# A change to a kernel

A Trainium2 kernel in raw Bass. Each change is traced through the code before it is run; then its result is given, and at the end why.

## The inputs

From the reference program:

~~~python
kernel_name = 'mk_prb_d1_jaxref_r4_bb15a5'
~~~

The reference program's inputs, by name, type and shape:

~~~text
L0_attn_x: float32 [2, 2048, 256]
L0_attn_w_down_q: float32 [128, 256]
L0_attn_w_down_kv: float32 [128, 256]
L0_attn_w_up_q: float32 [1024, 128]
L0_attn_w_up_k: float32 [1024, 128]
L0_attn_w_up_v: float32 [1024, 128]
L0_attn_w_out: float32 [256, 1024]
L0_attn_ln_scale: float32 [256]
L0_attn_ln_bias: float32 [256]
L0_ffn_router_w: float32 [256, 16]
L0_ffn_w_gate_up: float32 [16, 256, 512]
L0_ffn_w_down: float32 [16, 256, 256]
~~~

## The kernel

This version passes the check below. Parts that the changes do not touch are left out, as marked.

~~~python
from contextlib import ExitStack
import concourse.bass as bass
import numpy as np
from concourse import mybir
ALU = mybir.AluOpType
ACT = mybir.ActivationFunctionType
AX = mybir.AxisListType
F32 = mybir.dt.float32
F32R = mybir.dt.float32r
U32 = mybir.dt.uint32
P = 128
B, S, D = 2, 2048, 256
H, DH = 16, 64
E, F = 16, 256
LATENT = 128
TOKENS = B * S
TILES = TOKENS // P
CH = 512
CT = CH // P
KD = D // P
KT = S // P
QC = S // CH
EPS = 1e-5
SCALE = 1.0 / 8.0
PAIRS = B * H // 2
CHOICES = 2
SLOT_TILES = 80
assert SLOT_TILES >= CHOICES * TOKENS // P + E - 1
def need(eng, semaphore, value):
    if isinstance(value, int) and value <= 0:
        return
    eng.wait_ge(semaphore, value)
def within(n, total):
    return not isinstance(n, int) or 0 <= n < total
class Memory:
    def __init__(self, nc, ctx):
        self.nc, self.ctx = nc, ctx
    def sb(self, name, shape, dtype=F32):
        return self.ctx.enter_context(self.nc.sbuf_tensor(name, shape, dtype))
    def bank(self, name):
        return self.ctx.enter_context(self.nc.psum_tensor(name, [P, CH], F32))
    def sem(self, name):
        return self.ctx.enter_context(self.nc.semaphore(name))
def phase_norm(nc, x, wdq, wdkv, wuv, router, ln_scale, ln_bias, identity, iota, earlier, iota_tiles,
               v_scratch, xn_scratch, acc_scratch, slot_rows, cT, slots, weights, tile_expert):
    chunks = TOKENS // CH
    with ExitStack() as ctx:
# ... lines 48 to 72 left out
        ident = m.sb("ident", [P, P])
# ... lines 74 to 81 left out
        both = m.sb("both", [P, TILES, E])
# ... lines 83 to 123 left out
        BOTH_SET = 9
        VN = 2 * CT
        def rolled(eng, chunk):
            for u in range(2):
                chunk(0, u)
            with eng.Fori(1, chunks // 2) as i:
                for u in range(2):
                    chunk(i, u)
# ... lines 132 to 143 left out
            def chunk(i, u):
                n = 2 * i + u
                need(sp, acc_set, n - 1)
                sp.dma_start(x_in[u][:, :, :], x_t[n]).then_inc(x_loaded[u], 16)
# ... lines 148 to 169 left out
        def _(dve):
            STEPS = 2 * (2 * CT + 1)
# ... lines 172 to 188 left out
            def chunk(i, u):
                n = 2 * i + u
                dve.wait_ge(x_loaded[u], 16 * (i + 1))
                need(dve, turned, 4 * (n - 1))
                need(dve, acc_set, n - 1)
                need(dve, kept[u], 64 * i)
                norm(i, u, 0, x_in[u], xn[u], norm1)
                dve.wait_ge(norm1, CT * (n + 1))
                norm(i, u, 1, xn[u], xn2[u], norm2)
                need(dve, latent, 2 * (n - 1))
                for k in range(KD):
                    dve.wait_ge(turned, 4 * n + 3 + k)
                    nc.vector.tensor_scalar(hT_c[u][:, k, :], t_bank[2 + k][:, :], scale_sb[:, k:k + 1],
                                            bias_sb[:, k:k + 1], ALU.mult, ALU.add).then_inc(evac_h, 1)
                need(dve, kept[u], 64 * i)
                for j in range(CT):
                    dve.wait_ge(v_done, VN * n + 2 * j + 2)
                    nc.vector.tensor_copy(v_c[u][:, H // 2:, j, :], v_bank[1][:, :].rearrange("p (h d) -> p h d", d=DH)).then_inc(v_out_v, 1)
                dve.wait_ge(routed, n + 1)
                nc.vector.tensor_copy(logits[:, bass.ds(CT * n, CT), :],
                                      c_bank[0][:, 0:CT * E].rearrange("p (j e) -> p j e", e=E)).then_inc(routed_out, 1)
# ... lines 210 to 269 left out
        def _(act):
            act.wait_ge(zeros_set, 1)
            for t in range(0, SLOT_TILES, 8):
                act.dma_start(slot_rows[P * t:P * (t + 8), :].rearrange("(p t) d -> p (t d)", p=P), zeros[:, :]).then_inc(cleared, 16)
            def chunk(i, u):
                n = 2 * i + u
                need(act, kept[u], 64 * i)
                need(act, routed, n - 1)
                for k in range(KD):
                    act.wait_ge(turned, 4 * n + 1 + k)
                    nc.scalar.activation(xnT_c[u][:, k, :], t_bank[k][:, :], ACT.Copy).then_inc(evac_x, 1)
                need(act, v_done, VN * (n - 1))
                for k in range(2):
                    act.wait_ge(latent, 2 * n + 1 + k)
                    nc.scalar.activation(c_c[u][:, k, :], c_bank[k][:, :], ACT.Copy).then_inc(latent_out, 1)
                for j in range(CT):
                    act.wait_ge(v_done, VN * n + 2 * j + 1)
                    nc.scalar.activation(v_c[u][:, 0:H // 2, j, :], v_bank[0][:, :].rearrange("p (h d) -> p h d", d=DH), ACT.Copy).then_inc(v_out_s, 1)
            rolled(act, chunk)
            act.wait_ge(gap_set, 1)
            nc.scalar.activation(ratio[:, :], gap[:, :], ACT.Exp).then_inc(ratio_set, 1)
            act.wait_ge(cleared, 16 * (SLOT_TILES // 8))
        @block.gpsimd
        def _(pool):
            def chunk(i, u):
                n = 2 * i + u
                for which in range(2):
                    pool.wait_ge(small, (4 * CT + 2) * n + (which + 1) * (2 * CT + 1))
                    nc.gpsimd.tensor_tensor(rstd[:, which, :], var_eps[:, which, :], minus_half[:, :], ALU.pow
                                            ).then_inc(rstd_set, 1)
                pool.wait_ge(norm1, CT * (n + 1))
                need(pool, kept[u], 64 * i)
                nc.gpsimd.tensor_tensor(res_c[u][:, :, :], x_in[u][:, :, :], xn[u][:, :, :],
                                        ALU.add).then_inc(acc_set, 1)
            nc.gpsimd.memset(zeros[:, :], 0.0).then_inc(zeros_set, 1)
            nc.gpsimd.memset(all_ones[:, :], 1.0).then_inc(half_set, 1)
            nc.gpsimd.memset(minus_half[:, :], -0.5).then_inc(half_set, 1)
            pool.wait_ge(half_set, 2)
            rolled(pool, chunk)
# ... lines 309 to 346 left out
def phase_experts(nc, w_gu, w_dn, w_qk, cos_t, sin_t, identity, xn_scratch, slot_rows, y_rows, qk_scratch,
                  cT, slots, tile_expert):
    PER = 16
    STEPS = PAIRS * 8
    FIRST = STEPS - SLOT_TILES
    assert FIRST % PER == 0 and SLOT_TILES % PER == 0
    with ExitStack() as ctx:
# ... lines 354 to 357 left out
        ident = m.sb("ident2", [P, P])
# ... lines 359 to 365 left out
        STAGES = 4
        stage = [m.sb(f"stage{n}", [P, D]) for n in range(STAGES)]
        rows = [m.sb(f"rows{u}", [P, D]) for u in range(2)]
# ... lines 369 to 402 left out
        def rolled(eng, step):
            def turn(i, tiles):
                for j in range(PER):
                    step(PER * i + j, i, j, tiles)
            turn(0, False)
            with eng.Fori(1, FIRST // PER) as i:
                turn(i, False)
            turn(FIRST // PER, True)
            with eng.Fori(FIRST // PER + 1, STEPS // PER - 1) as i:
                turn(i, True)
            turn(STEPS // PER - 1, True)
            for j in range(3):
                step(STEPS + j, STEPS // PER, j, True)
        def uses(i, j):
            return PER // 2 * i + j // 2 - FIRST // 2
        @block.sync
        def _(sp):
            def load_pair(pair, u):
                sp.dma_start(qk_sb[u][:, :, :], w_qk[pair % (H // 2)]).then_inc(w_in[u], 16)
            def load_rows(f, i, j):
                need(sp, xt_done, f - 1)
                sp.dma_start(rows[j % 2][:, :], slot_rows.rearrange("(t p) d -> t p d", p=P)[f]).then_inc(rows_in[j % 2], 16)
# ... lines 425 to 505 left out
        def _(act):
            act.dma_start(gu_sb[:, :, :, :], w_gu).then_inc(experts_in, 16)
            act.dma_start(dn_sb[:, :, :, :], w_dn).then_inc(experts_in, 16)
            def step(s, i, j, tiles):
                f = s - FIRST
                if within(s - 1, STEPS):
                    v = (j - 1) % 2
                    act.wait_ge(rot_done, s)
                    need(act, lo_done, s - 2)
                    need(act, stored[v], 32 * (8 * i + (j - 1) // 2))
                    nc.scalar.activation(hi[v][:, :], rot[v][:, :], ACT.Copy).then_inc(hi_done, 1)
                if tiles and within(f - 2, SLOT_TILES):
                    act.wait_ge(gt_done, f - 1)
                    need(act, y_done, f - 3)
                    nc.scalar.activation(gatedT[j % 2][:, :, :], gt_bank[:, 0:F].rearrange("p (k t) -> p k t", t=P), ACT.Copy).then_inc(gt_set, 1)
                if tiles and within(f - 1, SLOT_TILES):
                    act.wait_ge(g_done, f)
                    need(act, gated_set, f - 2)
                    nc.scalar.activation(silu[(j - 1) % 2][:, :], gu_bank[(j - 1) % 2][:, 0:F], ACT.Silu).then_inc(silu_done, 1)
            rolled(act, step)
# ... lines 526 to 561 left out
        def _(pool):
            def stage_in(t):
                if t >= STAGES:
                    pool.wait_ge(scattered[t % STAGES], 32 * (t // STAGES))
                pool.dma_start(stage[t % STAGES][:, :], xn_scratch.rearrange("n (j p) d -> (n j) p d", p=P)[t]).then_inc(staged[t % STAGES], 16)
            for t in range(STAGES - 1):
                stage_in(t)
            for t in range(TILES):
                if t + STAGES - 1 < TILES:
                    stage_in(t + STAGES - 1)
                pool.wait_ge(staged[t % STAGES], 16 * (t // STAGES + 1))
                for n in range(CHOICES):
                    nc.gpsimd.indirect_dma_start(slot_rows, bass.IndirectOffsetOnAxis(ap=slots[:, n, t:t + 1], axis=0),
                                                 stage[t % STAGES][:, :], None).then_inc(scattered[t % STAGES], 16)
def phase_attention(nc, identity, w_out, qk_scratch, v_scratch, acc_scratch, y_rows, slots, weights, out):
    HEADS = B * H
    CHUNKS = HEADS * QC
    ST = KT
    with ExitStack() as ctx:
        m = Memory(nc, ctx)
        q_hh = [m.sb(f"q_hh{u}", [P, S], F32R) for u in range(2)]
        q_lm = [m.sb(f"q_lm{u}", [DH + 1, S], F32R) for u in range(2)]
        k_hl = [m.sb(f"k_hl{u}", [P, S], F32R) for u in range(2)]
        k_h1 = [m.sb(f"k_h1{u}", [DH + 1, S], F32R) for u in range(2)]
        v_sb = [m.sb(f"v_sb{u}", [P, KT, DH]) for u in range(2)]
# ... lines 587 to 589 left out
        w_out_sb = m.sb("w_out_sb", [P, H, D])
        probs = [m.sb(f"probs{n}", [P, CH]) for n in range(8)]
        sums = [m.sb(f"sums{n}", [P, CH]) for n in range(2)]
        rsum = m.sb("rsum", [P, CH])
        normed = [m.sb(f"normed{n}", [P, CH]) for n in range(2)]
        maxes = [m.sb(f"maxes{n}", [P, CT, 4]) for n in range(2)]
        neg_max = [m.sb(f"neg_max{n}", [P, CT, DH + 1]) for n in range(2)]
        ident = m.sb("ident3", [P, P])
        ones_sb = m.sb("ones_sb", [P, P])
        s_bank = [m.bank(f"s_bank{n}") for n in range(2)]
        a_bank = [m.bank(f"a_bank{n}") for n in range(2)]
        o_bank = [m.bank(f"o_bank{n}") for n in range(2)]
        m_bank = [m.bank(f"m_bank{n}") for n in range(2)]
        consts_in = m.sem("consts_in")
        consts_set = m.sem("consts_set")
        head_in = [m.sem(f"head_in{u}") for u in range(2)]
        s_done = m.sem("s_done")
        exp_done = m.sem("exp_done")
        a_done = m.sem("a_done")
        max_done = m.sem("max_done")
        negmax_set = m.sem("negmax_set")
        row_done = m.sem("row_done")
        row_set = m.sem("row_set")
        pv_done = m.sem("pv_done")
        add_done = m.sem("add_done")
        l_done = m.sem("l_done")
        rsum_set = m.sem("rsum_set")
        norm_done = m.sem("norm_done")
        op_done = m.sem("op_done")
        acc_done3 = m.sem("acc_done3")
        out_done = m.sem("out_done")
        acc_in = m.sem("acc_in")
        slot_set = m.sem("slot_set")
        fetched = [m.sem(f"fetched{n}") for n in range(CHOICES)]
        passed3 = m.sem("passed3")
        mixed = m.sem("mixed")
        block = ctx.enter_context(nc.Block())
        def rolled(eng, chunk):
            def turn(i, cs):
                for c in cs:
                    chunk(8 * i + c, i, c)
            turn(-1, (6, 7))
            turn(0, range(8))
            with eng.Fori(1, CHUNKS // 8 - 1) as i:
                turn(i, range(8))
            turn(CHUNKS // 8 - 1, range(8))
            turn(CHUNKS // 8, (0, 1))
        @block.sync
        def _(sp):
            sp.dma_start(ident[:, :], identity).then_inc(consts_in, 16)
            for half in range(2):
                sp.dma_start(w_out_sb[DH * half:DH * (half + 1), :, :],
                             w_out.rearrange("(h d) n -> d h n", d=DH)).then_inc(consts_in, 16)
            def load(pair, u):
                rows = slice(DH * u, DH * (u + 1))
                src = qk_scratch[pair]
                for dst, kind in ((k_hl[u][0:DH, :], 2), (k_hl[u][DH:P, :], 3), (q_hh[u][0:DH, :], 0),
                                  (q_hh[u][DH:P, :], 0), (k_h1[u][0:DH, :], 2), (q_lm[u][0:DH, :], 1)):
                    sp.dma_start(dst.bitcast(F32), src[rows, kind, :]).then_inc(head_in[u], 16)
                b, pair_of_b = pair // (H // 2), pair % (H // 2)
                for c in range(QC):
                    sp.dma_start(v_sb[u][:, CT * c:CT * (c + 1), :],
                                 v_scratch[QC * b + c][:, bass.ds(2 * pair_of_b + u, 1), :, :].rearrange("p h j d -> p (h j) d")
                                 ).then_inc(head_in[u], 16)
            load(0, 0)
            sp.dma_start(acc[:, :, :], acc_scratch).then_inc(acc_in, 16)
            load(0, 1)
            with sp.Fori(1, PAIRS) as i:
                for u in range(2):
                    sp.wait_ge(pv_done, 16 * (2 * i + u - 1))
                    load(i, u)
            sp.wait_ge(acc_done3, 2 * CHUNKS)
            sp.wait_ge(mixed, CHUNKS // 2)
            sp.dma_start(out.rearrange("(t p) d -> p t d", p=P), acc[:, :, :]).then_inc(out_done, 16)
            sp.wait_ge(out_done, 16)
        @block.tensor
        def _(pe):
            pe.wait_ge(consts_in, 48)
            pe.wait_ge(consts_set, 7)
            def scores_T(k, i, c, kt):
                u, q = c // 4 % 2, CH * (c % 4)
                keys = slice(P * kt, P * (kt + 1))
                if kt == 0:
                    pe.wait_ge(head_in[u], 160 * (i + 1))
                    pe.wait_ge(row_set, k + 1)
                need(pe, exp_done, 16 * k + kt - 1)
                nc.tensor.matmul(s_bank[kt % 2][:, :], k_hl[u][:, keys], q_hh[u][:, q:q + CH], start=True, stop=False)
                nc.tensor.matmul(s_bank[kt % 2][:, :], k_h1[u][:, keys], q_lm[u][:, q:q + CH], start=False, stop=True
                                 ).then_inc(s_done, 1)
            def scores(k, i, c, n):
                i2, c = (i, c + 2) if c < 6 else (i + 1, c - 6)
                u, q = c // 4 % 2, CH * (c % 4) + P * (n // 4)
                if c % 4 == 0 and n == 0:
                    pe.wait_ge(head_in[u], 160 * (i2 + 1))
                need(pe, max_done, 16 * (k + 2) + n - 1)
                nc.tensor.matmul(a_bank[n % 2][:, :], q_hh[u][:, q:q + P], k_hl[u][:, CH * (n % 4):CH * (n % 4 + 1)],
                                 start=True, stop=True).then_inc(a_done, 1)
            def values(k, i, c, r):
                u = c // 4 % 2
                if r == 0:
                    need(pe, norm_done, k - 1)
                for t in range(4 * r, 4 * r + 4):
                    if t % 2 == 0:
                        pe.wait_ge(exp_done, 16 * k + t + 2)
                    half = t % 2
                    mm = nc.tensor.matmul(o_bank[c % 2][DH * half:DH * (half + 1), :], v_sb[u][:, t, :], probs[t % 8][:, :],
                                          start=(t < 2), stop=(t >= KT - 2))
                mm.then_inc(pv_done, 1)
            def output(k, i, c):
                i, c = (i, c) if c >= 0 else (i - 1, c + 8)
                head = (2 * i + c // 4) % H
                pe.wait_ge(norm_done, k + 1)
                need(pe, row_set, min(k + 3, CHUNKS) if isinstance(k, int) else k + 3)
                for half in range(2):
                    for t in range(2):
                        tile = slice(P * (2 * half + t), P * (2 * half + t + 1))
                        mm = nc.tensor.matmul(m_bank[half][:, D * t:D * (t + 1)], normed[c % 2][:, tile],
                                              w_out_sb[:, bass.ds(head, 1), :].rearrange("p h n -> p (h n)"), start=True, stop=True)
                    mm.then_inc(op_done, 1)
            def chunk(k, i, c):
                for r in range(4):
                    for t in range(4):
                        if within(k, CHUNKS):
                            scores_T(k, i, c, 4 * r + t)
                        if within(k + 2, CHUNKS):
                            scores(k, i, c, 4 * r + t)
                    if r == 0 and within(k - 1, CHUNKS):
                        values(k - 1, i, c - 1, 3)
                    if r > 0 and within(k, CHUNKS):
                        values(k, i, c, r - 1)
                    if r == 0 and within(k - 2, CHUNKS):
                        output(k - 2, i, c - 2)
                    if r == 2 and within(k + 1, CHUNKS):
                        pe.wait_ge(negmax_set, k + 2)
                        need(pe, acc_done3, 2 * (k - 2) + 1)
                        for t in range(CT):
                            mm = nc.tensor.transpose(m_bank[0][0:DH + 1, P * t:P * (t + 1)], neg_max[(c + 1) % 2][:, t, :], ident[:, :])
                        mm.then_inc(row_done, 1)
                    if r == 1 and within(k - 1, CHUNKS):
                        pe.wait_ge(add_done, 15 * k)
                        need(pe, acc_done3, 2 * (k - 2) + 2)
                        nc.tensor.matmul(m_bank[1][:, :], ones_sb[:, :], sums[(c - 1) % 2][:, :], start=True, stop=True
                                         ).then_inc(l_done, 1)
            rolled(pe, chunk)
        @block.scalar
        def _(act):
            def chunk(k, i, c):
                for t in range(ST):
                    if within(k, CHUNKS):
                        if t % 4 == 0:
                            need(act, pv_done, 4 * k + t // 4 - 1)
                        need(act, add_done, 15 * k + max(t - 8, 1) if t >= 8 else 15 * (k - 1) + t + 8)
                        act.wait_ge(s_done, 16 * k + t + 1)
                        nc.scalar.activation(probs[t % 8][:, :], s_bank[t % 2][:, :], ACT.Exp, scale=SCALE).then_inc(exp_done, 1)
                    if t == 11 and within(k + 1, CHUNKS):
                        c1 = (c + 1) % 8
                        act.wait_ge(row_done, k + 2)
                        nc.scalar.activation(q_lm[c1 // 4][DH:DH + 1, CH * (c1 % 4):CH * (c1 % 4 + 1)], m_bank[0][DH:DH + 1, :],
                                             ACT.Copy).then_inc(row_set, 1)
            rolled(act, chunk)
        @block.vector
        def _(dve):
            for n in range(2):
                nc.vector.memset(neg_max[n][:, :, :], 0.0).then_inc(consts_set, 1)
                nc.vector.memset(k_h1[n][DH:DH + 1, :].bitcast(F32), 1.0).then_inc(consts_set, 1)
                nc.vector.memset(q_lm[n][DH:DH + 1, :].bitcast(F32), 0.0).then_inc(consts_set, 1)
            nc.vector.memset(ones_sb[:, :], 1.0).then_inc(consts_set, 1)
            dve.wait_ge(consts_set, 7)
            dve.wait_ge(acc_in, 16)
            def add_output(k, i, c, half):
                i, c = (i, c - 2) if c >= 2 else (i - 1, c + 6)
                tile = TILES // B * (i // (PAIRS // B)) + CT * (c % 4) + 2 * half
                at = acc[:, bass.ds(tile, 2), :]
                dve.wait_ge(op_done, 2 * k + half + 1)
                need(dve, acc_done3, 2 * k + half - 7)
                need(dve, mixed, (8 * i + c + 2) // 2 if isinstance(k, int) else 4 * i + (c + 2) // 2)
                nc.vector.tensor_tensor(at, m_bank[half][:, :].rearrange("p (t n) -> p t n", n=D), at, ALU.add
                                        ).then_inc(acc_done3, 1)
            def chunk(k, i, c):
                for r in range(4):
                    for n in range(4 * r, 4 * r + 4):
                        if within(k + 2, CHUNKS):
                            dve.wait_ge(a_done, 16 * (k + 2) + n + 1)
                            nc.vector.tensor_reduce(maxes[c % 2][:, r, n % 4:n % 4 + 1], a_bank[n % 2][:, :], AX.X, ALU.max
                                                    ).then_inc(max_done, 1)
                        if r == 1 and n % 2 == 1 and within(k - 2, CHUNKS):
                            add_output(k - 2, i, c, n % 4 // 2)
                        if r >= 2 and n % 2 == 1 and within(k - 1, CHUNKS):
                            part = slice(P * ((n - 8) // 2), P * ((n - 8) // 2 + 1))
                            dve.wait_ge(l_done, k)
                            need(dve, norm_done, k - 1)
                            nc.vector.reciprocal(rsum[:, part], m_bank[1][:, part]).then_inc(rsum_set, 1)
                if c % 2 == 1 and within(k, CHUNKS):
                    n, tile = c // 2 % 2, 2 * i + c // 4
                    dve.wait_ge(fetched[n], 16 * (tile + 1))
                    need(dve, acc_done3, 2 * (k - 1))
                    need(dve, mixed, 4 * i + c // 2)
                    at = acc[:, bass.ds(tile, 1), :].rearrange("p t d -> p (t d)")
                    nc.vector.scalar_tensor_tensor(at, y_in[n][:, :], weights[:, n, bass.ds(tile, 1)], at, ALU.mult, ALU.add
                                                   ).then_inc(mixed, 1)
                if within(k + 2, CHUNKS):
                    dve.wait_ge(max_done, 16 * (k + 3))
                    need(dve, row_done, k + 1)
                    nc.vector.tensor_reduce(neg_max[c % 2][:, :, DH:DH + 1], maxes[c % 2][:, :, :], AX.X, ALU.max, negate=True
                                            ).then_inc(negmax_set, 1)
                if within(k - 1, CHUNKS):
                    dve.wait_ge(rsum_set, 4 * k)
                    dve.wait_ge(pv_done, 4 * k)
                    need(dve, op_done, 2 * (k - 2))
                    nc.vector.tensor_tensor(normed[(c - 1) % 2][:, :], o_bank[(c - 1) % 2][:, :], rsum[:, :], ALU.mult
                                            ).then_inc(norm_done, 1)
            rolled(dve, chunk)
        @block.gpsimd
        def _(pool):
            def chunk(k, i, c):
                if not within(k, CHUNKS):
                    return
                if c % 2 == 0:
                    n, tile = c // 2 % 2, 2 * i + c // 4
                    need(pool, mixed, 4 * i + c // 2 - 1)
                    need(pool, fetched[n], 16 * tile)
                    nc.gpsimd.tensor_copy(slot_now[n][:, :], slots[:, n, bass.ds(tile, 1)]).then_inc(slot_set, 1)
                    pool.wait_ge(slot_set, 4 * i + c // 2 + 1)
                    pool.sem_inc(passed3, 1)
                    nc.gpsimd.indirect_dma_start(y_in[n][:, :], None, y_rows, bass.IndirectOffsetOnAxis(ap=slot_now[n][:, :], axis=0)
                                                 ).then_inc(fetched[n], 16)
                total = sums[c % 2]
                need(pool, l_done, k - 1)
                for t in range(1, ST):
                    pool.wait_ge(exp_done, 16 * k + t + 1)
                    need(pool, add_done, 15 * k + t - 1)
                    nc.gpsimd.tensor_tensor(total[:, :], probs[0][:, :] if t == 1 else total[:, :], probs[t % 8][:, :], ALU.add
                                            ).then_inc(add_done, 1)
            rolled(pool, chunk)
def program(nc, x, wdq, wdkv, w_qk, wuv, w_out, ln_scale, ln_bias, router, w_gu, w_dn,
            identity, iota, earlier, iota_tiles, cos_t, sin_t, out):
    def scratch(name, shape):
        return nc.dram_tensor(name, shape, F32).ap()
    v_scratch = scratch("v_scratch", (TOKENS // CH, P, H, CT, DH))
    qk_scratch = scratch("qk_scratch", (PAIRS, P, 4, S))
    xn_scratch = scratch("xn_scratch", (TOKENS // CH, CH, D))
    acc_scratch = scratch("acc_scratch", (P, TILES, D))
    slot_rows = scratch("slot_rows", (SLOT_TILES * P, D))
    y_rows = scratch("y_rows", (SLOT_TILES * P, D))
    with ExitStack() as ctx:
        slots = ctx.enter_context(nc.sbuf_tensor("slots", [P, CHOICES, TILES], U32))
        weights = ctx.enter_context(nc.sbuf_tensor("weights", [P, CHOICES, TILES], F32))
        with ExitStack() as inner:
            cT = inner.enter_context(nc.sbuf_tensor("cT", [P, 2, TOKENS], F32))
            tile_expert = inner.enter_context(nc.sbuf_tensor("tile_expert", [1, SLOT_TILES], mybir.dt.int32))
            phase_norm(nc, x, wdq, wdkv, wuv, router, ln_scale, ln_bias, identity, iota, earlier, iota_tiles,
                       v_scratch, xn_scratch, acc_scratch, slot_rows, cT, slots, weights, tile_expert)
            phase_experts(nc, w_gu, w_dn, w_qk, cos_t, sin_t, identity, xn_scratch, slot_rows, y_rows, qk_scratch,
                          cT, slots, tile_expert)
        phase_attention(nc, identity, w_out, qk_scratch, v_scratch, acc_scratch, y_rows, slots, weights, out)
# ... lines 845 to 851 left out
def kernel(**inputs):
# ... lines 853 to 861 left out
    arrays = {
# ... lines 863 to 874 left out
        "iota": np.tile(np.arange(E, dtype=np.float32), (P, 1)),
# ... lines 876 to 882 left out
    for name, array in arrays.items():
        feeds[f"in_{name}"] = np.ascontiguousarray(array)
        args.append(nc.dram_tensor(f"in_{name}", array.shape, F32, kind="ExternalInput").ap())
    args.append(nc.dram_tensor("out_0", (TOKENS, D), F32, kind="ExternalOutput").ap())
# ... lines 887 to 890 left out
~~~

## The check

Each version is built for the chip and then run in the instruction-level simulator with its race detector on. The run must end, and the outputs must be finite and agree with the reference within bounds. A version can fail by a data race, a semaphore race, a deadlock, NaN or inf, wrong values, a read of memory that it has not written, or a refusal by the build. The simulator fills memory that was never written with NaN and refuses most reads of bytes that still belong to an earlier tile.

## Change 1, to the kernel above

~~~diff
--- before.py
+++ after.py
@@ -574,35 +574,41 @@
                     nc.gpsimd.indirect_dma_start(slot_rows, bass.IndirectOffsetOnAxis(ap=slots[:, n, t:t + 1], axis=0),
                                                  stage[t % STAGES][:, :], None).then_inc(scattered[t % STAGES], 16)
 def phase_attention(nc, identity, w_out, qk_scratch, v_scratch, acc_scratch, y_rows, slots, weights, out):
-    HEADS = B * H
-    CHUNKS = HEADS * QC
-    ST = KT
+    CHUNKS = PAIRS * 8
+    GROUPS = CHUNKS // 2
+    PER = 16
+    ST = 16
+    Q_LOAD, K_LOAD = 6 * 16, 14 * 16
+    ADDS = (5, 6)
+    AFTER = ({0: 1, 1: 1, 3: 2, 4: 3, 5: 4, 7: 5}, {0: 1, 1: 2, 3: 3, 4: 4, 5: 5, 7: 6})
     with ExitStack() as ctx:
         m = Memory(nc, ctx)
         q_hh = [m.sb(f"q_hh{u}", [P, S], F32R) for u in range(2)]
         q_lm = [m.sb(f"q_lm{u}", [DH + 1, S], F32R) for u in range(2)]
-        k_hl = [m.sb(f"k_hl{u}", [P, S], F32R) for u in range(2)]
-        k_h1 = [m.sb(f"k_h1{u}", [DH + 1, S], F32R) for u in range(2)]
-        v_sb = [m.sb(f"v_sb{u}", [P, KT, DH]) for u in range(2)]
+        k_hl = [[m.sb(f"k_hl{w}{u}", [P, S], F32R) for u in range(2)] for w in range(2)]
+        k_h1 = [[m.sb(f"k_h1{w}{u}", [DH + 1, S], F32R) for u in range(2)] for w in range(2)]
+        v_sb = [[m.sb(f"v_sb{w}{u}", [P, KT, DH]) for u in range(2)] for w in range(2)]
         acc = m.sb("acc", [P, TILES, D])
         slot_now = [m.sb(f"slot_now{n}", [P, 1], U32) for n in range(CHOICES)]
         y_in = [m.sb(f"y_in{n}", [P, D]) for n in range(CHOICES)]
-        w_out_sb = m.sb("w_out_sb", [P, H, D])
-        probs = [m.sb(f"probs{n}", [P, CH]) for n in range(8)]
-        sums = [m.sb(f"sums{n}", [P, CH]) for n in range(2)]
+        w_out_sb = m.sb("w_out_sb", [P, H // 2, D])
+        probs = m.sb("probs", [P, 8, CH])
+        pair_sum = [m.sb(f"pair_sum{n}", [P, 2, CH]) for n in range(2)]
+        sums = [m.sb(f"sums{n}", [P, 2, CH]) for n in range(2)]
         rsum = m.sb("rsum", [P, CH])
         normed = [m.sb(f"normed{n}", [P, CH]) for n in range(2)]
         maxes = [m.sb(f"maxes{n}", [P, CT, 4]) for n in range(2)]
         neg_max = [m.sb(f"neg_max{n}", [P, CT, DH + 1]) for n in range(2)]
         ident = m.sb("ident3", [P, P])
-        ones_sb = m.sb("ones_sb", [P, P])
+        ones_sb = m.sb("ones_sb", [P, DH])
         s_bank = [m.bank(f"s_bank{n}") for n in range(2)]
         a_bank = [m.bank(f"a_bank{n}") for n in range(2)]
         o_bank = [m.bank(f"o_bank{n}") for n in range(2)]
         m_bank = [m.bank(f"m_bank{n}") for n in range(2)]
         consts_in = m.sem("consts_in")
         consts_set = m.sem("consts_set")
-        head_in = [m.sem(f"head_in{u}") for u in range(2)]
+        q_in = [m.sem(f"q_in{n}") for n in range(QC)]
+        k_in = [m.sem(f"k_in{w}") for w in range(2)]
         s_done = m.sem("s_done")
         exp_done = m.sem("exp_done")
         a_done = m.sem("a_done")
@@ -611,6 +617,7 @@
         row_done = m.sem("row_done")
         row_set = m.sem("row_set")
         pv_done = m.sem("pv_done")
+        pair_done = m.sem("pair_done")
         add_done = m.sem("add_done")
         l_done = m.sem("l_done")
         rsum_set = m.sem("rsum_set")
@@ -627,198 +634,246 @@
         def rolled(eng, chunk):
             def turn(i, cs):
                 for c in cs:
-                    chunk(8 * i + c, i, c)
-            turn(-1, (6, 7))
-            turn(0, range(8))
-            with eng.Fori(1, CHUNKS // 8 - 1) as i:
-                turn(i, range(8))
-            turn(CHUNKS // 8 - 1, range(8))
-            turn(CHUNKS // 8, (0, 1))
+                    chunk(PER * i + c, i, c)
+            turn(-1, (PER - 3, PER - 2, PER - 1))
+            turn(0, range(PER))
+            with eng.Fori(1, CHUNKS // PER - 1) as i:
+                turn(i, range(PER))
+            turn(CHUNKS // PER - 1, range(PER))
+            turn(CHUNKS // PER, (0, 1))
+        def group(i, c):
+            return PER // 2 * i + c // 2
+        def ahead(i, c, n):
+            return i + (c + n) // PER, (c + n) % PER
+        def adds(i, c, n):
+            return PER // 2 * sum(ADDS) * i + sum(ADDS) * (c // 2) + ADDS[0] * (c % 2) + AFTER[c % 2][n]
         @block.sync
         def _(sp):
+            def load_q(pair, n):
+                at = slice(CH * n, CH * (n + 1))
+                for u in range(2):
+                    src = qk_scratch[pair][DH * u:DH * (u + 1), :, at]
+                    for dst, kind in ((q_hh[u][0:DH, at], 0), (q_hh[u][DH:P, at], 0), (q_lm[u][0:DH, at], 1)):
+                        sp.dma_start(dst.bitcast(F32), src[:, kind, :]).then_inc(q_in[n], 16)
+            def load_k(pair, w):
+                b, pair_of_b = pair // (H // 2), pair % (H // 2)
+                for u in range(2):
+                    src = qk_scratch[pair][DH * u:DH * (u + 1), :, :]
+                    for dst, kind in ((k_hl[w][u][0:DH, :], 2), (k_hl[w][u][DH:P, :], 3), (k_h1[w][u][0:DH, :], 2)):
+                        sp.dma_start(dst.bitcast(F32), src[:, kind, :]).then_inc(k_in[w], 16)
+                    for c in range(QC):
+                        sp.dma_start(v_sb[w][u][:, CT * c:CT * (c + 1), :],
+                                     v_scratch[QC * b + c][:, bass.ds(2 * pair_of_b + u, 1), :, :].rearrange("p h j d -> p (h j) d")
+                                     ).then_inc(k_in[w], 16)
+            load_k(0, 0)
+            for n in range(QC):
+                load_q(0, n)
             sp.dma_start(ident[:, :], identity).then_inc(consts_in, 16)
-            for half in range(2):
-                sp.dma_start(w_out_sb[DH * half:DH * (half + 1), :, :],
-                             w_out.rearrange("(h d) n -> d h n", d=DH)).then_inc(consts_in, 16)
-            def load(pair, u):
-                rows = slice(DH * u, DH * (u + 1))
-                src = qk_scratch[pair]
-                for dst, kind in ((k_hl[u][0:DH, :], 2), (k_hl[u][DH:P, :], 3), (q_hh[u][0:DH, :], 0),
-                                  (q_hh[u][DH:P, :], 0), (k_h1[u][0:DH, :], 2), (q_lm[u][0:DH, :], 1)):
-                    sp.dma_start(dst.bitcast(F32), src[rows, kind, :]).then_inc(head_in[u], 16)
-                b, pair_of_b = pair // (H // 2), pair % (H // 2)
-                for c in range(QC):
-                    sp.dma_start(v_sb[u][:, CT * c:CT * (c + 1), :],
-                                 v_scratch[QC * b + c][:, bass.ds(2 * pair_of_b + u, 1), :, :].rearrange("p h j d -> p (h j) d")
-                                 ).then_inc(head_in[u], 16)
-            load(0, 0)
+            sp.dma_start(w_out_sb[:, :, :], w_out.rearrange("(h p) n -> p h n", p=P)).then_inc(consts_in, 16)
             sp.dma_start(acc[:, :, :], acc_scratch).then_inc(acc_in, 16)
-            load(0, 1)
-            with sp.Fori(1, PAIRS) as i:
-                for u in range(2):
-                    sp.wait_ge(pv_done, 16 * (2 * i + u - 1))
-                    load(i, u)
-            sp.wait_ge(acc_done3, 2 * CHUNKS)
+            load_k(1, 1)
+            def turn(i, last):
+                for w in range(2):
+                    if last and w == 1:
+                        return
+                    for n in range(QC):
+                        sp.wait_ge(s_done, 16 * (PER * i + 8 * w + 2 * n + 2))
+                        load_q(2 * i + w + 1, n)
+                    if not last:
+                        sp.wait_ge(pv_done, 4 * (PER * i + 8 * w + 8))
+                        load_k(2 * i + w + 2, w)
+            with sp.Fori(0, PAIRS // 2 - 1) as i:
+                turn(i, False)
+            turn(PAIRS // 2 - 1, True)
+            sp.wait_ge(acc_done3, 2 * GROUPS)
             sp.wait_ge(mixed, CHUNKS // 2)
             sp.dma_start(out.rearrange("(t p) d -> p t d", p=P), acc[:, :, :]).then_inc(out_done, 16)
             sp.wait_ge(out_done, 16)
         @block.tensor
         def _(pe):
-            pe.wait_ge(consts_in, 48)
-            pe.wait_ge(consts_set, 7)
-            def scores_T(k, i, c, kt):
-                u, q = c // 4 % 2, CH * (c % 4)
-                keys = slice(P * kt, P * (kt + 1))
-                if kt == 0:
-                    pe.wait_ge(head_in[u], 160 * (i + 1))
-                    pe.wait_ge(row_set, k + 1)
-                need(pe, exp_done, 16 * k + kt - 1)
-                nc.tensor.matmul(s_bank[kt % 2][:, :], k_hl[u][:, keys], q_hh[u][:, q:q + CH], start=True, stop=False)
-                nc.tensor.matmul(s_bank[kt % 2][:, :], k_h1[u][:, keys], q_lm[u][:, q:q + CH], start=False, stop=True
+            pe.wait_ge(consts_in, 32)
+            pe.wait_ge(consts_set, 9)
+            def scores_T(k, i, c, n):
+                w, u, q = c // 8, n % 2, CH * (c // 2 % QC)
+                tile = 8 * (c % 2) + n // 2
+                keys = slice(P * tile, P * (tile + 1))
+                if n == 0 and c % 2 == 0:
+                    pe.wait_ge(row_set, k + 2)
+                need(pe, exp_done, 16 * k + n - 1)
+                nc.tensor.matmul(s_bank[n % 2][:, :], k_hl[w][u][:, keys], q_hh[u][:, q:q + CH], start=True, stop=False)
+                nc.tensor.matmul(s_bank[n % 2][:, :], k_h1[w][u][:, keys], q_lm[u][:, q:q + CH], start=False, stop=True
                                  ).then_inc(s_done, 1)
             def scores(k, i, c, n):
-                i2, c = (i, c + 2) if c < 6 else (i + 1, c - 6)
-                u, q = c // 4 % 2, CH * (c % 4) + P * (n // 4)
-                if c % 4 == 0 and n == 0:
-                    pe.wait_ge(head_in[u], 160 * (i2 + 1))
-                need(pe, max_done, 16 * (k + 2) + n - 1)
-                nc.tensor.matmul(a_bank[n % 2][:, :], q_hh[u][:, q:q + P], k_hl[u][:, CH * (n % 4):CH * (n % 4 + 1)],
+                i, c = ahead(i, c, 3)
+                w, u, slot = c // 8, c % 2, c // 2 % QC
+                q = CH * slot + P * (n // 4)
+                if n == 0 and c % 8 == 0:
+                    pe.wait_ge(k_in[w], K_LOAD * (i + 1))
+                if n == 0 and c % 2 == 0:
+                    pe.wait_ge(q_in[slot], Q_LOAD * (2 * i + w + 1))
+                need(pe, max_done, 16 * (k + 3) + n - 1)
+                nc.tensor.matmul(a_bank[n % 2][:, :], q_hh[u][:, q:q + P], k_hl[w][u][:, CH * (n % 4):CH * (n % 4 + 1)],
                                  start=True, stop=True).then_inc(a_done, 1)
             def values(k, i, c, r):
-                u = c // 4 % 2
-                if r == 0:
-                    need(pe, norm_done, k - 1)
-                for t in range(4 * r, 4 * r + 4):
-                    if t % 2 == 0:
-                        pe.wait_ge(exp_done, 16 * k + t + 2)
-                    half = t % 2
-                    mm = nc.tensor.matmul(o_bank[c % 2][DH * half:DH * (half + 1), :], v_sb[u][:, t, :], probs[t % 8][:, :],
-                                          start=(t < 2), stop=(t >= KT - 2))
+                if r == 0 and c % 2 == 0:
+                    need(pe, norm_done, group(i, c) - 1)
+                for n in range(4 * r, 4 * r + 4):
+                    u = n % 2
+                    if u == 0:
+                        pe.wait_ge(exp_done, 16 * k + n + 2)
+                    mm = nc.tensor.matmul(o_bank[c // 2 % 2][DH * u:DH * (u + 1), :], v_sb[c // 8][u][:, 8 * (c % 2) + n // 2, :],
+                                          probs[:, n % 8, :], start=(c % 2 == 0 and n < 2), stop=(c % 2 == 1 and n >= ST - 2))
                 mm.then_inc(pv_done, 1)
             def output(k, i, c):
-                i, c = (i, c) if c >= 0 else (i - 1, c + 8)
-                head = (2 * i + c // 4) % H
-                pe.wait_ge(norm_done, k + 1)
-                need(pe, row_set, min(k + 3, CHUNKS) if isinstance(k, int) else k + 3)
+                i, c = ahead(i, c, -3)
+                pair = (2 * i + c // 8) % (H // 2)
+                pe.wait_ge(norm_done, group(i, c) + 1)
+                need(pe, row_set, min(k + 2, CHUNKS) if isinstance(k, int) else k + 2)
                 for half in range(2):
                     for t in range(2):
                         tile = slice(P * (2 * half + t), P * (2 * half + t + 1))
-                        mm = nc.tensor.matmul(m_bank[half][:, D * t:D * (t + 1)], normed[c % 2][:, tile],
-                                              w_out_sb[:, bass.ds(head, 1), :].rearrange("p h n -> p (h n)"), start=True, stop=True)
+                        mm = nc.tensor.matmul(m_bank[half][:, D * t:D * (t + 1)], normed[c // 2 % 2][:, tile],
+                                              w_out_sb[:, bass.ds(pair, 1), :].rearrange("p h n -> p (h n)"), start=True, stop=True)
                     mm.then_inc(op_done, 1)
             def chunk(k, i, c):
+                g = group(i, c)
                 for r in range(4):
                     for t in range(4):
                         if within(k, CHUNKS):
                             scores_T(k, i, c, 4 * r + t)
-                        if within(k + 2, CHUNKS):
+                        if within(k + 3, CHUNKS):
                             scores(k, i, c, 4 * r + t)
                     if r == 0 and within(k - 1, CHUNKS):
-                        values(k - 1, i, c - 1, 3)
+                        values(k - 1, *ahead(i, c, -1), 3)
                     if r > 0 and within(k, CHUNKS):
                         values(k, i, c, r - 1)
-                    if r == 0 and within(k - 2, CHUNKS):
-                        output(k - 2, i, c - 2)
-                    if r == 2 and within(k + 1, CHUNKS):
-                        pe.wait_ge(negmax_set, k + 2)
-                        need(pe, acc_done3, 2 * (k - 2) + 1)
+                    if r == 0 and c % 2 == 1 and within(g - 1, GROUPS):
+                        output(k, i, c)
+                    if r == 2 and within(k + 2, CHUNKS):
+                        pe.wait_ge(negmax_set, k + 3)
+                        need(pe, acc_done3, 2 * (g - 2 + c % 2) + 1)
                         for t in range(CT):
-                            mm = nc.tensor.transpose(m_bank[0][0:DH + 1, P * t:P * (t + 1)], neg_max[(c + 1) % 2][:, t, :], ident[:, :])
+                            mm = nc.tensor.transpose(m_bank[0][0:DH + 1, P * t:P * (t + 1)], neg_max[c % 2][:, t, :], ident[:, :])
                         mm.then_inc(row_done, 1)
-                    if r == 1 and within(k - 1, CHUNKS):
-                        pe.wait_ge(add_done, 15 * k)
-                        need(pe, acc_done3, 2 * (k - 2) + 2)
-                        nc.tensor.matmul(m_bank[1][:, :], ones_sb[:, :], sums[(c - 1) % 2][:, :], start=True, stop=True
-                                         ).then_inc(l_done, 1)
+                    if r == 1 and c % 2 == 0 and within(g - 1, GROUPS):
+                        pe.wait_ge(add_done, sum(ADDS) * g)
+                        need(pe, acc_done3, 2 * (g - 1))
+                        for u in range(2):
+                            mm = nc.tensor.matmul(m_bank[1][DH * u:DH * (u + 1), :], ones_sb[:, :], sums[(c // 2 - 1) % 2][:, u, :],
+                                                  start=True, stop=True)
+                        mm.then_inc(l_done, 1)
             rolled(pe, chunk)
         @block.scalar
         def _(act):
             def chunk(k, i, c):
-                for t in range(ST):
+                for n in range(ST):
                     if within(k, CHUNKS):
-                        if t % 4 == 0:
-                            need(act, pv_done, 4 * k + t // 4 - 1)
-                        need(act, add_done, 15 * k + max(t - 8, 1) if t >= 8 else 15 * (k - 1) + t + 8)
-                        act.wait_ge(s_done, 16 * k + t + 1)
-                        nc.scalar.activation(probs[t % 8][:, :], s_bank[t % 2][:, :], ACT.Exp, scale=SCALE).then_inc(exp_done, 1)
-                    if t == 11 and within(k + 1, CHUNKS):
-                        c1 = (c + 1) % 8
-                        act.wait_ge(row_done, k + 2)
-                        nc.scalar.activation(q_lm[c1 // 4][DH:DH + 1, CH * (c1 % 4):CH * (c1 % 4 + 1)], m_bank[0][DH:DH + 1, :],
-                                             ACT.Copy).then_inc(row_set, 1)
+                        if n % 4 == 0:
+                            need(act, pv_done, 4 * k + n // 4 - 1)
+                        if n % 2 == 0 and (n >= 8 or not isinstance(k, int) or k > 0):
+                            before, pair = (k, n // 2 - 4) if n >= 8 else (k - 1, n // 2 + 4)
+                            if pair % 4 >= 2:
+                                act.wait_ge(pair_done, 2 * before + pair // 4 + 1)
+                            else:
+                                act.wait_ge(add_done, adds(*(ahead(i, c, 0) if n >= 8 else ahead(i, c, -1)), pair))
+                        act.wait_ge(s_done, 16 * k + n + 1)
+                        nc.scalar.activation(probs[:, n % 8, :], s_bank[n % 2][:, :], ACT.Exp, scale=SCALE).then_inc(exp_done, 1)
+                    if n == 11 and within(k + 2, CHUNKS):
+                        q = CH * (ahead(i, c, 2)[1] // 2 % QC)
+                        act.wait_ge(row_done, k + 3)
+                        nc.scalar.activation(q_lm[c % 2][DH:DH + 1, q:q + CH], m_bank[0][DH:DH + 1, :], ACT.Copy).then_inc(row_set, 1)
             rolled(act, chunk)
         @block.vector
         def _(dve):
             for n in range(2):
                 nc.vector.memset(neg_max[n][:, :, :], 0.0).then_inc(consts_set, 1)
-                nc.vector.memset(k_h1[n][DH:DH + 1, :].bitcast(F32), 1.0).then_inc(consts_set, 1)
                 nc.vector.memset(q_lm[n][DH:DH + 1, :].bitcast(F32), 0.0).then_inc(consts_set, 1)
+                for w in range(2):
+                    nc.vector.memset(k_h1[w][n][DH:DH + 1, :].bitcast(F32), 1.0).then_inc(consts_set, 1)
             nc.vector.memset(ones_sb[:, :], 1.0).then_inc(consts_set, 1)
-            dve.wait_ge(consts_set, 7)
+            dve.wait_ge(consts_set, 9)
             dve.wait_ge(acc_in, 16)
             def add_output(k, i, c, half):
-                i, c = (i, c - 2) if c >= 2 else (i - 1, c + 6)
-                tile = TILES // B * (i // (PAIRS // B)) + CT * (c % 4) + 2 * half
+                g = group(i, c) - 1
+                i1, c1 = ahead(i, c, -3)
+                tile = TILES // B * (i1 // (PAIRS // B // 2)) + CT * (c1 // 2 % QC) + 2 * half
                 at = acc[:, bass.ds(tile, 2), :]
-                dve.wait_ge(op_done, 2 * k + half + 1)
-                need(dve, acc_done3, 2 * k + half - 7)
-                need(dve, mixed, (8 * i + c + 2) // 2 if isinstance(k, int) else 4 * i + (c + 2) // 2)
+                dve.wait_ge(op_done, 2 * g + half + 1)
+                need(dve, acc_done3, 2 * g + half - 7)
+                need(dve, mixed, g + 1)
                 nc.vector.tensor_tensor(at, m_bank[half][:, :].rearrange("p (t n) -> p t n", n=D), at, ALU.add
                                         ).then_inc(acc_done3, 1)
+            def add_pair(k, i, c, n):
+                dve.wait_ge(exp_done, 16 * k + 8 * n + 8)
+                if not isinstance(k, int) or k > 0:
+                    dve.wait_ge(add_done, adds(*ahead(i, c, -1), 4 * n + 3))
+                nc.vector.tensor_tensor(pair_sum[n][:, :, :], probs[:, 4:6, :], probs[:, 6:8, :], ALU.add).then_inc(pair_done, 1)
             def chunk(k, i, c):
+                g = group(i, c)
                 for r in range(4):
                     for n in range(4 * r, 4 * r + 4):
-                        if within(k + 2, CHUNKS):
-                            dve.wait_ge(a_done, 16 * (k + 2) + n + 1)
-                            nc.vector.tensor_reduce(maxes[c % 2][:, r, n % 4:n % 4 + 1], a_bank[n % 2][:, :], AX.X, ALU.max
+                        if within(k + 3, CHUNKS):
+                            dve.wait_ge(a_done, 16 * (k + 3) + n + 1)
+                            nc.vector.tensor_reduce(maxes[(c + 1) % 2][:, r, n % 4:n % 4 + 1], a_bank[n % 2][:, :], AX.X, ALU.max
                                                     ).then_inc(max_done, 1)
-                        if r == 1 and n % 2 == 1 and within(k - 2, CHUNKS):
-                            add_output(k - 2, i, c, n % 4 // 2)
-                        if r >= 2 and n % 2 == 1 and within(k - 1, CHUNKS):
+                        if n == 1 and within(k - 1, CHUNKS):
+                            add_pair(k - 1, *ahead(i, c, -1), 1)
+                        if n == 9 and within(k, CHUNKS):
+                            add_pair(k, i, c, 0)
+                        if r == 1 and n % 2 == 1 and c % 2 == 1 and within(g - 1, GROUPS):
+                            add_output(k, i, c, n % 4 // 2)
+                        if r >= 2 and n % 2 == 1 and c % 2 == 0 and within(g - 1, GROUPS):
                             part = slice(P * ((n - 8) // 2), P * ((n - 8) // 2 + 1))
-                            dve.wait_ge(l_done, k)
-                            need(dve, norm_done, k - 1)
+                            dve.wait_ge(l_done, g)
+                            need(dve, norm_done, g - 1)
                             nc.vector.reciprocal(rsum[:, part], m_bank[1][:, part]).then_inc(rsum_set, 1)
                 if c % 2 == 1 and within(k, CHUNKS):
-                    n, tile = c // 2 % 2, 2 * i + c // 4
+                    n, tile = c // 2 % 2, 4 * i + c // 4
                     dve.wait_ge(fetched[n], 16 * (tile + 1))
-                    need(dve, acc_done3, 2 * (k - 1))
-                    need(dve, mixed, 4 * i + c // 2)
+                    need(dve, acc_done3, 2 * g)
+                    need(dve, mixed, g)
                     at = acc[:, bass.ds(tile, 1), :].rearrange("p t d -> p (t d)")
                     nc.vector.scalar_tensor_tensor(at, y_in[n][:, :], weights[:, n, bass.ds(tile, 1)], at, ALU.mult, ALU.add
                                                    ).then_inc(mixed, 1)
-                if within(k + 2, CHUNKS):
-                    dve.wait_ge(max_done, 16 * (k + 3))
-                    need(dve, row_done, k + 1)
-                    nc.vector.tensor_reduce(neg_max[c % 2][:, :, DH:DH + 1], maxes[c % 2][:, :, :], AX.X, ALU.max, negate=True
+                if within(k + 3, CHUNKS):
+                    dve.wait_ge(max_done, 16 * (k + 4))
+                    need(dve, row_done, k + 2)
+                    nc.vector.tensor_reduce(neg_max[(c + 1) % 2][:, :, DH:DH + 1], maxes[(c + 1) % 2][:, :, :], AX.X, ALU.max, negate=True
                                             ).then_inc(negmax_set, 1)
-                if within(k - 1, CHUNKS):
-                    dve.wait_ge(rsum_set, 4 * k)
+                if c % 2 == 0 and within(g - 1, GROUPS):
+                    dve.wait_ge(rsum_set, 4 * g)
                     dve.wait_ge(pv_done, 4 * k)
-                    need(dve, op_done, 2 * (k - 2))
-                    nc.vector.tensor_tensor(normed[(c - 1) % 2][:, :], o_bank[(c - 1) % 2][:, :], rsum[:, :], ALU.mult
-                                            ).then_inc(norm_done, 1)
+                    need(dve, op_done, 2 * (g - 2))
+                    v = (c // 2 - 1) % 2
+                    nc.vector.tensor_tensor(normed[v][:, :], o_bank[v][:, :], rsum[:, :], ALU.mult).then_inc(norm_done, 1)
             rolled(dve, chunk)
         @block.gpsimd
         def _(pool):
             def chunk(k, i, c):
                 if not within(k, CHUNKS):
                     return
+                g = group(i, c)
                 if c % 2 == 0:
-                    n, tile = c // 2 % 2, 2 * i + c // 4
-                    need(pool, mixed, 4 * i + c // 2 - 1)
+                    n, tile = c // 2 % 2, 4 * i + c // 4
+                    need(pool, mixed, g - 1)
                     need(pool, fetched[n], 16 * tile)
                     nc.gpsimd.tensor_copy(slot_now[n][:, :], slots[:, n, bass.ds(tile, 1)]).then_inc(slot_set, 1)
-                    pool.wait_ge(slot_set, 4 * i + c // 2 + 1)
+                    pool.wait_ge(slot_set, g + 1)
                     pool.sem_inc(passed3, 1)
                     nc.gpsimd.indirect_dma_start(y_in[n][:, :], None, y_rows, bass.IndirectOffsetOnAxis(ap=slot_now[n][:, :], axis=0)
                                                  ).then_inc(fetched[n], 16)
-                total = sums[c % 2]
-                need(pool, l_done, k - 1)
-                for t in range(1, ST):
-                    pool.wait_ge(exp_done, 16 * k + t + 1)
-                    need(pool, add_done, 15 * k + t - 1)
-                    nc.gpsimd.tensor_tensor(total[:, :], probs[0][:, :] if t == 1 else total[:, :], probs[t % 8][:, :], ALU.add
+                    need(pool, l_done, g - 1)
+                total = sums[c // 2 % 2]
+                for pair in ((1, 3, 4, 5, 7) if c % 2 == 0 else (0, 1, 3, 4, 5, 7)):
+                    if pair % 4 == 3:
+                        pool.wait_ge(pair_done, 2 * k + pair // 4 + 1)
+                        term = pair_sum[pair // 4][:, :, :]
+                    else:
+                        pool.wait_ge(exp_done, 16 * k + 2 * pair + 2)
+                        term = probs[:, 2 * (pair % 4):2 * (pair % 4) + 2, :]
+                    first = c % 2 == 0 and pair == 1
+                    need(pool, add_done, adds(i, c, pair) - 1)
+                    nc.gpsimd.tensor_tensor(total[:, :, :], probs[:, 0:2, :] if first else total[:, :, :], term, ALU.add
                                             ).then_inc(add_done, 1)
             rolled(pool, chunk)
 def program(nc, x, wdq, wdkv, w_qk, wuv, w_out, ln_scale, ln_bias, router, w_gu, w_dn,
~~~

### Trace

1. Hunks in order.
   - Constants: CHUNKS = 16*8 = 128, GROUPS = 64, PER = 16, and the `ADDS`/`AFTER` tables.
   - Buffers: `k_hl`, `k_h1`, `v_sb` gain a second index w; `w_out_sb` is [P, 8, 256]; `probs` is one tile; `pair_sum` is new; `sums` holds two heads; `ones_sb` is [P, 64].
   - Semaphores: `head_in` becomes `q_in[4]` and `k_in[2]`; `pair_done` is new.
   - `rolled`: the prologue is now three chunks (13, 14, 15 of turn -1), and two trail.
   - sync: split loads. tensor: two heads per chunk, scores three chunks ahead, transposes two ahead, output once per group. scalar: the row copy is two ahead. vector: `add_pair`, new counts. gpsimd: fewer, wider adds.

2. Space per partition.
   - q tiles 32768, k tiles 65536, `v_sb` 16384, `acc` 32768, `y_in` 2048, `w_out_sb` 8192, `probs` 16384.
   - `pair_sum` 8192, `sums` 8192, `rsum` 2048, `normed` 4096, small tiles about 3.5 KiB with slots and weights.
   - The total is about 200100 bytes, under about 212,800. PSUM still uses eight banks.

3. Loads.
   - `k_in[w]` receives 2*(3+4) = 14 DMAs of 16, matching `K_LOAD`; `q_in[n]` receives 6, matching `Q_LOAD`.
   - Slot 0 is reloaded at `s_done` 32, after chunk 1. Its next pair's first score is at chunk 8, issued in chunk 5. Slot 3 reloads after chunk 7 and is needed in chunk 11.
   - `load_k(2, 0)` waits for `pv_done` 32, which is chunks 0..7 complete, and its use begins three chunks before chunk 16. All counts agree.

4. Does `probs` reuse lose an exponent?
   - Exp n = 8 needs `adds(i, c, 0)`: in an even chunk, add 1, which reads slots 0:2 and 2:4.
   - Slots 4..7 are covered by `pair_done`: n = 12 needs 2k+1, and n = 4 needs 2(k-1)+2.
   - Adds per group are 5+6 = 11, and the `AFTER` entries match the order of the gpsimd loop. The `pv_done` waits cover the matmul readers: n = 8 needs 4k+1, so values r = 0 is complete.

5. Groups, output and accumulator.
   - `o_bank` halves hold the two heads, started at even c with n < 2. The 64-column `ones_sb` matmul puts each head's sum in its own half, so `rsum` matches `o_bank`. `(h p) n` with p = 128 stacks the same two heads.
   - `norm_done` g-1 protects the `o_bank` reused two groups later.
   - `add_output` for group g-1 needs `mixed` g, supplied at the preceding odd chunk. The mix of group g needs `acc_done3` 2g, supplied earlier in that chunk. At the end, turn 8 needs `mixed` 64, which exists.

6. Can the engines block one another?
   - `add_pair(k-1, 1)` sits after maximum n = 1 and waits for all exponents of k-1. PE has already issued those scores, and their exps need only earlier adds and `pv_done` 4(k-1)+2, issued in chunk k-1. No cycle appears. ACT n = 4 of chunk k needs `pv_done` 4k, which PE issues after scores_T 0..3.

7. Row pipeline, steady state. In chunk k, PE transposes row k+2 into `m_bank[0][0:DH + 1, ...]`. ACT then copies `m_bank[0][DH:DH + 1, :]` and increments `row_set`. Since PE overwrites the same bank at the next transpose, the question is what makes PE wait for ACT's read of the previous row.
   - Even k ≥ 0: `if n == 0 and c % 2 == 0: pe.wait_ge(row_set, k + 2)` covers row k+1.
   - Odd k with g ≥ 1: `need(pe, row_set, ...)` in `output` supplies k+2.
   - k = 1: no output runs, but by r = 2 PE has waited for `exp_done` 26, from exps behind row 2's copy on ACT, whose queue the Trainium skill's ScalarE/PSUM material calls strict FIFO ("PSUM — Partial Sum Buffer").

8. The prologue by hand.
   - k = -3 (c = 13): `k + 2` is -1, so no transpose; scores of row 0 run.
   - k = -2 (c = 14): at r = 2 PE waits for `negmax_set` 1 and transposes row 0, raising `row_done` to 1. ACT, at n = 11, waits for `row_done` 1 and reads `m_bank[0]`.
   - k = -1 (c = 15): at r = 2 PE waits for `negmax_set` 2 and transposes row 1 into the same partitions, 0..64, of the same bank.
   - In chunk -1 there is no `scores_T` (k is negative), no `output` (g = -1, so g-1 = -2) and no `values`. The `acc_done3` amount is 2*(-1-2+1)+1 = -3, which `need` skips. Thus neither `row_set` nor `exp_done` is waited for.

9. Could DVE carry the order instead?
   - `negmax_set` 2 is raised at the end of DVE's chunk -2, after `max_done` 32; its `need(dve, row_done, k + 2)` is 0 there and is skipped. Its other waits are on `a_done`, fed by PE alone.
   - `need(pe, max_done, ...)` for row 2's scores leads back to PE and DVE only. No wait on this path leads to an ACT increment: ACT has issued no exp yet, and its only increment is `row_set` 1.
   - PE's own FIFO orders the two transposes, not ACT's read. So ACT's read of row 0 and PE's write of row 1 are unordered.
   - The first PE wait on `row_set` is in chunk 0, for value 2, after the second transpose has been issued.

10. Was this closed before the change? There the only prologue transpose was row 0 in chunk -1. Row 1 came in chunk 0, behind `pe.wait_ge(row_set, k + 1)` = 1. Moving the transpose one chunk earlier placed row 1 ahead of every such wait.

11. Consequence. The accesses share `m_bank[0]`, partition 64, one by PE and one by ACT. The Trainium skill's PSUM page says a TensorE write and a ScalarE access in one bank and quadrant at once is a collision, and a late ACT would copy row 1's maxima into head 0's row. ACT has the duration of roughly a chunk of scores to finish, so values may come out right on the usual timing. The missing order exists on every schedule.

12. Weighing. Counts, loads, space and the exponent ring close. The one open place is the prologue transpose of row 1 over row 0's unread copy in `m_bank[0]`. The forecast is that the race detector reports it as an unordered PSUM access; the residual doubt is whether the detector reports accesses that lie well apart in time.

Verdict before the run: it fails with a data race (chance of passing: 17 in 100).

### Result

The version failed with a data race.

~~~text
PsumBankConflict: PSUM bank conflict (core 0): PE WRITE(m_bank0) and the earlier Activation READ(m_bank0) both use PSUM bank 6, partitions 64-95, and nothing orders them: the earlier instruction is Activation instruction #366 and engine PE is only synchronized with Activation instructions through #365.
Prior Instruction I-15667 : ACT Activation wait:S[row_done]>=1 out=[dt.float32r@q_lm0_set+131072:[[2048, 1], [1, 512]]] in=[dt.float32@m_bank0_set+32768:[[512, 1], [1, 512]], 0, 1, 0] func=ActivationFunctionType.Copy  update:S[row_set]++1
Current Instruction I-9352 :  PE Matmult wait:S[negmax_set]>=2 out=[dt.float32@m_bank0_set:[[512, 65], [1, 128]]] in=[dt.float32@ident3_set:[[128, 128], [1, 128]], dt.float32@neg_max1_set:[[260, 128], [1, 65]]] start_tensor_calc=True stop_tensor_calc=True is_transpose=True tile_size=(128, 128) tile_position=(0, 0) 
~~~

## Trying a fix

Steps 8 and 9 found this: PE Matmult I-9352, behind `negmax_set` 2, is row 1's transpose; Activation #366 is row 0's copy, and PE is ordered only through #365. The transpose itself needs `row_set` k + 2, which also makes the k = 1 order direct.

~~~diff
--- before.py
+++ after.py
@@ -752,4 +752,5 @@
                     if r == 2 and within(k + 2, CHUNKS):
                         pe.wait_ge(negmax_set, k + 3)
+                        need(pe, row_set, k + 2)
                         need(pe, acc_done3, 2 * (g - 2 + c % 2) + 1)
                         for t in range(CT):
~~~

In chunk -1 the new amount is 1, raised by ACT's copy in chunk -2, which needs only the transpose already issued. Chunk -2 asks for 0 and skips. Later, row k+1's copy sits in ACT's chunk k-1 behind work that PE has issued by then, so no cycle forms. No space is added. A later race hidden by this early stop is the remaining risk, though the rings of `probs`, `m_bank` and `acc` agree when recounted. Chance of passing: 90 in 100.

The patched version passed the check.

The run confirms that `need(pe, row_set, k + 2)` closes the reported pair and brings no deadlock; the patched version was not run on a chip. It cures the fault. The transposes still run two chunks ahead. Given up is only the overlap of row 1's transpose with row 0's copy: for k >= 0 the waits already printed, directly or through `exp_done`, carry the same order. No further place to mend shows in the printed lines.

## Why change 1 failed

The rule is the simulator's, in its message: a PE write and an ACT read in one bank and the same partitions have to be ordered. PE's queue order between two transposes says nothing of ACT's read between them; a count that ACT raises with that read, or with a later compute instruction, does.

Before the change, row 1's transpose stood in chunk 0, behind `pe.wait_ge(row_set, k + 1)` = 1.

On a chip the hazard is real: by the Trainium skill's PSUM page a collision is not arbitrated. Whether ACT would lag long enough to be hit is not run.

The trace in hindsight. The trace's forecast was right. Step 8 decided it, with step 9 excluding DVE as a carrier; the run of the patched version bears both out.

Step 6 is false in "their exps need only earlier adds and `pv_done`": besides the scores that the step names, ACT's queue holds the row copy, ahead of exps 12 to 15, behind `act.wait_ge(row_done, k + 3)`. That adds no cycle, as the transpose it waits for does not wait for those exps.

Step 11's "roughly a chunk of scores" is right as a count, since sixteen `scores` matmuls stand between the two transposes; that this is time enough for ACT is a guess. The doubt in step 12 is settled: the detector reports the pair from missing order.

To carry over. When a software pipeline is deepened by a stage, run each prologue trip by hand: for a PSUM bank rewritten by PE, check that a wait on the earlier reader's own semaphore, on the count of a later compute instruction or of an explicit drain of that reader's engine, or on another engine's count that is raised only after such a wait, or else an all-engine barrier that drains, still precedes every write in trips where the steady-state waits are skipped.
